# First raw-Bass version of the fused pre-LayerNorm masked graph-attention kernel: staging prologue, hi/lo float32r matmuls, and a hand-synchronised five-engine software pipeline over 48 row blocks

A Trainium2 kernel in raw Bass, reviewed for correctness before it was run.

## The reference

~~~python
import numpy as np
import jax
import jax.numpy as jnp
def _softmax(x, axis=-1):
    return jax.nn.softmax(x, axis=axis)
def _gelu(x):
    return jax.nn.gelu(x, approximate=True)
def _silu(x):
    return jax.nn.silu(x)
def _sigmoid(x):
    return jax.nn.sigmoid(x)
def _layernorm(x, axis=-1, eps=1e-05):
    m = jnp.mean(x, axis=axis, keepdims=True)
    v = jnp.var(x, axis=axis, keepdims=True)
    return (x - m) / jnp.sqrt(v + eps)
def _scatter_add(tgt, idx, src, axis=0):
    return tgt.at[idx].add(src)
def _segment_sum(src, seg, n):
    return jax.ops.segment_sum(src, seg, n)
kernel_name = 'mk_adj_preln_d1_adj_r2_062b97'
def setup_inputs(seed: int=0):
    np.random.seed(seed)
    _w = jnp.asarray
    def _rec_inputs():
        import jax
        import jax.numpy as jnp
        _gk = jax.random.key(seed)
        x = -0.001003 + 1 * jax.random.normal(jax.random.fold_in(_gk, 1), (6144, 128), jnp.float32)
        _a = jax.random.bernoulli(jax.random.fold_in(_gk, 2), 0.00260417, (6144, 6144))
        adj = _a.astype(jnp.int32)
        return (x, adj)
    x, adj = _rec_inputs()
    def _L0_gnn_setup():
        import jax, jax.numpy as jnp
        import numpy as np
        M = 6144
        N = 6144
        D = 128
        TEMPERATURE = 0.07
        NEG_PAD = jnp.float32(-2 ** 32 + 1)
        key = jax.random.key(seed)
        k1, k2, k3, k4 = jax.random.split(key, 4)
        xx_anchor = jax.random.normal(k1, (M, D), dtype=jnp.float32)
        inp = jax.random.normal(k2, (N, D), dtype=jnp.float32)
        adj = (jax.random.uniform(k3, (M, N)) < 0.002).astype(jnp.int32)
        limit = jnp.sqrt(6.0 / (D + D)).astype(jnp.float32)
        weight = jax.random.uniform(k4, (D, D), minval=-limit, maxval=limit, dtype=jnp.float32)
        return {'xx_anchor': xx_anchor, 'input': inp, 'adj': adj, 'weight': weight}
    _L0_gnn_all = _L0_gnn_setup()
    _L0_gnn_in = {k: v for k, v in _L0_gnn_all.items() if k in ('input', 'weight')}
    del _L0_gnn_all
    return {'x': x, 'adj': adj, 'L0_gnn_input': _L0_gnn_in['input'], 'L0_gnn_weight': _L0_gnn_in['weight']}
def reference(x, adj, L0_gnn_input, L0_gnn_weight):
    import jax
    import jax.numpy as jnp
    def _L0_gnn_ref(xx_anchor, input, adj, weight):
        import jax, jax.numpy as jnp
        import numpy as np
        M = 6144
        N = 6144
        D = 128
        TEMPERATURE = 0.07
        NEG_PAD = jnp.float32(-2 ** 32 + 1)
        anchor_adj = jnp.einsum('md,de,ne->mn', xx_anchor, weight, input)
        scores = jnp.where(adj > 0, anchor_adj, NEG_PAD)
        atten = jax.nn.softmax(scores / TEMPERATURE, axis=1)
        return atten @ input
    h = jnp.maximum(_layernorm(x, axis=-1), 0.0)
    x = x + _L0_gnn_ref(h, L0_gnn_input, adj, L0_gnn_weight)
    return x
_drawn_inputs = setup_inputs
def setup_inputs(seed=0):
    import zlib
    import numpy as np
    out = dict(_drawn_inputs(seed))
    spreads = {}
    factors = {}
    for name, (base, spread) in spreads.items():
        noise = np.random.default_rng([zlib.crc32(name.encode()), seed]).standard_normal(out[name].shape)
        drawn = base * np.exp(spread * noise) if base else spread * noise
        out[name] = jnp.asarray(drawn.astype(out[name].dtype))
    for name, factor in factors.items():
        out[name] = (out[name] * factor).astype(out[name].dtype)
    return out
~~~

## The kernel

A first version; none has passed the check yet.

The kernel normalises and rectifies x, projects it through the weight, scores it against all 6144 inputs, masks by adjacency, applies softmax, multiplies by the inputs and adds x. V and its transpose stay resident in SBUF as float32r hi/lo pairs, so that fast matmuls keep close to fp32 accuracy. Each row block's probability transposes and value products trail its scores by 14 and 16 steps, which keeps TensorE fed while the other engines mask, exponentiate and split. All ordering is by explicit semaphores, and the middle row blocks run in per-engine `Fori` loops.

~~~python
from contextlib import ExitStack
import concourse.bass as bass
from concourse import mybir
ALU = mybir.AluOpType
ACT = mybir.ActivationFunctionType
AX_X = mybir.AxisListType.X
F32 = mybir.dt.float32
F32R = mybir.dt.float32r
BF16 = mybir.dt.bfloat16
I32 = mybir.dt.int32
P = 128
BANK = 512
UNIT = 2 * BANK
TEMPERATURE = 0.07
EPS = 1e-5
MASKED = -(2.0 ** 100)
LOWEST = -3.0e38
ADJ_RING = 4
MASK_RING = 3
PT_RING = 4
def gnn_attention(nc, x, adj, inp, weight, out):
    M, D = x.shape
    N = inp.shape[0]
    RB = M // P
    CH = N // P
    UNITS = N // UNIT
    STEPS = N // BANK
    CPS = BANK // P
    T_LAG = STEPS + 2
    PV_LAG = T_LAG + 2
    assert D == P and M % (2 * P) == 0 and N % UNIT == 0
    assert STEPS % PT_RING == 0 and UNITS % MASK_RING == 0 and 2 * UNITS % ADJ_RING == 0
    with ExitStack() as ctx:
        def sb(name, shape, dt):
            return ctx.enter_context(nc.sbuf_tensor(name, shape, dt))
        def psum(name, shape, dt):
            return ctx.enter_context(nc.psum_tensor(name, shape, dt))
        def sem(name):
            return ctx.enter_context(nc.semaphore(name))
        v_hilo = sb("v_hilo", [P, CH, 2, D], F32R)
        vt_hi = sb("vt_hi", [P, N], F32R)
        vt_lo = sb("vt_lo", [P, N], F32R)
        probs = sb("probs", [P, 2, N], F32)
        adj_in = sb("adj_in", [P, ADJ_RING, UNIT], I32)
        mask_add = sb("mask_add", [P, MASK_RING, UNIT], BF16)
        pt_hi = sb("pt_hi", [P, PT_RING, BANK], F32R)
        pt_lo = sb("pt_lo", [P, PT_RING, BANK], F32R)
        w_sb = sb("w_sb", [P, D], F32)
        ident = sb("ident", [P, P], F32)
        x_ln = sb("x_ln", [P, 2, D], F32)
        x_res = sb("x_res", [P, 2, D], F32)
        h_norm = sb("h_norm", [P, D], F32)
        h_t = sb("h_t", [P, P], F32)
        q_full = sb("q_full", [P, P], F32)
        q_hi = sb("q_hi", [P, 2, P], F32R)
        q_lo = sb("q_lo", [P, 2, P], F32R)
        stats = sb("stats", [P, RB, 6], F32)
        mean = sb("mean", [P, RB], F32)
        rstd = sb("rstd", [P, RB], F32)
        stat_a = sb("stat_a", [P, RB], F32)
        stat_b = sb("stat_b", [P, RB], F32)
        unit_max = sb("unit_max", [P, 2, UNITS], F32)
        neg_max = sb("neg_max", [P, 2], F32)
        unit_sum = sb("unit_sum", [P, 2, UNITS], F32)
        row_sum = sb("row_sum", [P, 2], F32)
        inv_sum = sb("inv_sum", [P, 2], F32)
        out_part = sb("out_part", [P, D], F32)
        out_sb = sb("out_sb", [P, 2, D], F32)
        ps_scores = psum("ps_scores", [P, 2, UNIT], F32)
        ps_pt = psum("ps_pt", [P, 2, BANK], F32)
        ps_out = psum("ps_out", [P, 2, 2 * D], F32)
        ps_q = psum("ps_q", [P, BANK], F32)
        v_loaded = [sem(f"v_loaded{u}") for u in range(UNITS)]
        x_loaded = [sem(f"x_loaded{u}") for u in range(2)]
        w_loaded = sem("w_loaded")
        x_ln_loaded = [sem(f"x_ln_loaded{s}") for s in range(2)]
        x_res_loaded = [sem(f"x_res_loaded{s}") for s in range(2)]
        adj_loaded = [sem(f"adj_loaded{s}") for s in range(ADJ_RING)]
        out_stored = [sem(f"out_stored{s}") for s in range(2)]
        ident_zeroed = sem("ident_zeroed")
        ident_ready = sem("ident_ready")
        vt_ready = sem("vt_ready")
        vt_hi_done = sem("vt_hi_done")
        vt_lo_done = sem("vt_lo_done")
        v_hi_done = sem("v_hi_done")
        v_lo_done = sem("v_lo_done")
        stat_step = sem("stat_step")
        var_ready = sem("var_ready")
        std_ready = sem("std_ready")
        rstd_ready = sem("rstd_ready")
        norm_done = sem("norm_done")
        ht_ready = sem("ht_ready")
        relu_done = sem("relu_done")
        q_ready = sem("q_ready")
        q_scaled = sem("q_scaled")
        q_lo_done = sem("q_lo_done")
        mask_ready = sem("mask_ready")
        scores_ready = sem("scores_ready")
        masked_done = sem("masked_done")
        max_ready = sem("max_ready")
        exp_done = sem("exp_done")
        pt_ready = sem("pt_ready")
        pt_hi_done = sem("pt_hi_done")
        pt_lo_done = sem("pt_lo_done")
        pv_done = sem("pv_done")
        sum_ready = sem("sum_ready")
        inv_ready = sem("inv_ready")
        part_ready = sem("part_ready")
        out_ready = sem("out_ready")
        block = ctx.enter_context(nc.Block())
        def tile_behind(i, par, k, lag):
            t = STEPS + k - lag
            if t >= 0:
                return 2 * i + par - 1, (par + 1) % 2, t
            return 2 * i + par - 2, par, t + STEPS
        def exists(i, rb):
            return not isinstance(i, int) or 0 <= rb < RB
        def rows(i, par, shift=0):
            if isinstance(i, int):
                return slice((2 * i + par + shift) * P, (2 * i + par + shift + 1) * P)
            return bass.ds(i * (2 * P) + (par + shift) * P, P)
        @block.sync
        def _(sp):
            v_stage = probs[:, 1, :].rearrange("p (c d) -> p c d", d=D)
            x_stage = probs[:, 0, :].rearrange("p (c d) -> p c d", d=D)
            v_dram = inp.rearrange("(c p) d -> p c d", p=P)
            x_dram = x.rearrange("(c p) d -> p c d", p=P)
            cu = CH // UNITS
            for u in range(UNITS):
                sp.dma_start(v_stage[:, u * cu:(u + 1) * cu, :],
                             v_dram[:, u * cu:(u + 1) * cu, :]).then_inc(v_loaded[u], 16)
            hx = RB // 2
            for u in range(2):
                sp.dma_start(x_stage[:, u * hx:(u + 1) * hx, :],
                             x_dram[:, u * hx:(u + 1) * hx, :]).then_inc(x_loaded[u], 16)
            sp.dma_start(x_ln[:, 0, :], x[0:P, :]).then_inc(x_ln_loaded[0], 16)
            sp.dma_start(w_sb[:], weight).then_inc(w_loaded, 16)
            def row_block(i, par):
                r = 2 * i + par
                if exists(i, r):
                    for u in range(UNITS):
                        slot = (UNITS * par + u) % ADJ_RING
                        if not isinstance(i, int) or UNITS * r + u >= ADJ_RING:
                            sp.wait_ge(mask_ready, UNITS * r + u - ADJ_RING + 1)
                        sp.dma_start(adj_in[:, slot, :],
                                     adj[rows(i, par), u * UNIT:(u + 1) * UNIT]).then_inc(adj_loaded[slot], 16)
                        if u == 0 and exists(i, r + 1) and not (isinstance(i, int) and r + 1 >= RB):
                            if not isinstance(i, int) or r >= 1:
                                sp.wait_ge(norm_done, r)
                            load_x_ln(i, par)
                        if u == 2:
                            store_and_reload(i, par)
                else:
                    store_and_reload(i, par)
            def load_x_ln(i, par):
                sp.dma_start(x_ln[:, (par + 1) % 2, :],
                             x[rows(i, par, 1), :]).then_inc(x_ln_loaded[(par + 1) % 2], 16)
            def store_and_reload(i, par):
                r = 2 * i + par
                if exists(i, r - 3):
                    sp.wait_ge(out_ready, r - 2)
                    sp.dma_start(out[rows(i, par, -3), :],
                                 out_sb[:, (par + 1) % 2, :]).then_inc(out_stored[(par + 1) % 2], 16)
                if exists(i, r - 1):
                    sp.dma_start(x_res[:, (par + 1) % 2, :],
                                 x[rows(i, par, -1), :]).then_inc(x_res_loaded[(par + 1) % 2], 16)
            row_block(0, 0)
            row_block(0, 1)
            row_block(1, 0)
            row_block(1, 1)
            with sp.Fori(2, RB // 2 - 1) as i:
                row_block(i, 0)
                row_block(i, 1)
            row_block(RB // 2 - 1, 0)
            row_block(RB // 2 - 1, 1)
            row_block(RB // 2, 0)
            sp.wait_ge(out_ready, RB - 1)
            sp.dma_start(out[(RB - 2) * P:(RB - 1) * P, :], out_sb[:, 0, :]).then_inc(out_stored[0], 16)
            sp.wait_ge(out_ready, RB)
            sp.dma_start(out[(RB - 1) * P:RB * P, :], out_sb[:, 1, :]).then_inc(out_stored[1], 16)
            sp.wait_ge(out_stored[0], 16 * (RB // 2))
            sp.wait_ge(out_stored[1], 16 * (RB // 2))
        @block.gpsimd
        def _(pool):
            nc.gpsimd.memset(ident[:], 0.0).then_inc(ident_zeroed, 1)
            pool.wait_ge(ident_zeroed, 1)
            nc.gpsimd.affine_select(out=ident[:], in_=ident[:], compare_op=ALU.not_equal, fill=1.0,
                                    base=0, pattern=[[-1, P]], channel_multiplier=1).then_inc(ident_ready, 1)
            def normalise(b, par, first):
                if first:
                    pool.wait_ge(rstd_ready, 1)
                    pool.wait_ge(x_ln_loaded[0], 16)
                else:
                    pool.wait_ge(x_ln_loaded[par], 16 * ((b - par) // 2 + 1) if isinstance(b, int) else load_count[0])
                    pool.wait_ge(ht_ready, b)
                col = slice(b, b + 1) if isinstance(b, int) else bass.ds(b, 1)
                nc.gpsimd.tensor_scalar(h_norm[:], x_ln[:, par, :], mean[:, col], rstd[:, col],
                                        ALU.subtract, ALU.mult).then_inc(norm_done, 1)
            load_count = [None]
            def split_q(b, par):
                pool.wait_ge(q_scaled, 2 * b + 2)
                nc.gpsimd.tensor_tensor(q_lo[:, par, :], q_full[:], q_hi[:, par, :].bitcast(F32),
                                        ALU.subtract).then_inc(q_lo_done, 1)
            def row_block(i, par):
                r = 2 * i + par
                if not exists(i, r):
                    return
                for u in range(UNITS):
                    slot = (UNITS * par + u) % ADJ_RING
                    pool.wait_ge(adj_loaded[slot], 16 * (i * (2 * UNITS // ADJ_RING) + (UNITS * par + u) // ADJ_RING + 1))
                    if not isinstance(i, int) or UNITS * r + u >= MASK_RING:
                        pool.wait_ge(masked_done, UNITS * r + u - MASK_RING + 1)
                    nc.gpsimd.tensor_scalar(mask_add[:, u % MASK_RING, :], adj_in[:, slot, :], 0.0, MASKED,
                                            ALU.is_le, ALU.mult).then_inc(mask_ready, 1)
                    if u == 0 and exists(i, r + 1):
                        load_count[0] = 16 * (i + 1 + par)
                        normalise(r + 1, (par + 1) % 2, False)
                    if u == 3 and exists(i, r + 1):
                        split_q(r + 1, (par + 1) % 2)
            normalise(0, 0, True)
            split_q(0, 0)
            for u in range(UNITS):
                cu = CH // UNITS
                pool.wait_ge(v_hi_done, u + 1)
                nc.gpsimd.tensor_tensor(
                    v_hilo[:, u * cu:(u + 1) * cu, 1, :],
                    probs[:, 1, u * UNIT:(u + 1) * UNIT].rearrange("p (c d) -> p c d", d=D),
                    v_hilo[:, u * cu:(u + 1) * cu, 0, :].bitcast(F32), ALU.subtract).then_inc(v_lo_done, 1)
            row_block(0, 0)
            row_block(0, 1)
            with pool.Fori(1, RB // 2 - 1) as i:
                row_block(i, 0)
                row_block(i, 1)
            row_block(RB // 2 - 1, 0)
            row_block(RB // 2 - 1, 1)
        @block.tensor
        def _(pe):
            pe.wait_ge(ident_ready, 1)
            for u in range(UNITS):
                pe.wait_ge(v_loaded[u], 16)
                if u >= 2:
                    pe.wait_ge(vt_lo_done, u - 1)
                for c in range(UNIT // P):
                    last = nc.tensor.transpose(ps_scores[:, u % 2, c * P:(c + 1) * P],
                                               probs[:, 1, u * UNIT + c * P:u * UNIT + (c + 1) * P], ident[:])
                last.then_inc(vt_ready, 1)
            def transpose_h(b):
                pe.wait_ge(norm_done, b + 1)
                nc.tensor.transpose(ps_q[:, 0:P], h_norm[:], ident[:]).then_inc(ht_ready, 1)
            def project_q(b):
                pe.wait_ge(relu_done, b + 1)
                nc.tensor.matmul(ps_q[:, P:2 * P], w_sb[:], h_t[:], start=True, stop=True).then_inc(q_ready, 1)
            def scores(i, par, k):
                r, u = 2 * i + par, k // 2
                if k == 0:
                    pe.wait_ge(q_lo_done, r + 1)
                if k % 2 == 0 and (not isinstance(i, int) or UNITS * r + u >= 2):
                    pe.wait_ge(masked_done, UNITS * r + u - 1)
                dst = ps_scores[:, u % 2, (k % 2) * BANK:(k % 2 + 1) * BANK]
                cols = slice(k * BANK, (k + 1) * BANK)
                nc.tensor.matmul(dst, q_hi[:, par, :], vt_hi[:, cols], start=True, stop=False)
                nc.tensor.matmul(dst, q_hi[:, par, :], vt_lo[:, cols], start=False, stop=False)
                last = nc.tensor.matmul(dst, q_lo[:, par, :], vt_hi[:, cols], start=False, stop=True)
                if k % 2 == 1:
                    last.then_inc(scores_ready, 1)
            def transpose_probs(rb, par, t):
                if t % 2 == 0:
                    pe.wait_ge(exp_done, UNITS * rb + t // 2 + 1)
                if not isinstance(rb, int) or STEPS * rb + t >= 2:
                    pe.wait_ge(pt_lo_done, STEPS * rb + t - 1)
                for c in range(CPS):
                    last = nc.tensor.transpose(ps_pt[:, t % 2, c * P:(c + 1) * P],
                                               probs[:, par, t * BANK + c * P:t * BANK + (c + 1) * P], ident[:])
                last.then_inc(pt_ready, 1)
            def times_v(rb, par, t):
                if t == 0 and (not isinstance(rb, int) or rb >= 2):
                    pe.wait_ge(out_ready, rb - 1)
                pe.wait_ge(pt_lo_done, STEPS * rb + t + 1)
                for c in range(CPS):
                    ch = t * CPS + c
                    cols = slice(c * P, (c + 1) * P)
                    nc.tensor.matmul(ps_out[:, par, :], pt_hi[:, t % PT_RING, cols], v_hilo[:, ch, :, :],
                                     start=(ch == 0), stop=False)
                    last = nc.tensor.matmul(ps_out[:, par, 0:D], pt_lo[:, t % PT_RING, cols], v_hilo[:, ch, 0, :],
                                            start=False, stop=(ch == CH - 1))
                last.then_inc(pv_done, 1)
            def row_block(i, par):
                r = 2 * i + par
                for k in range(STEPS):
                    if exists(i, r):
                        scores(i, par, k)
                    rb, tpar, t = tile_behind(i, par, k, T_LAG)
                    if exists(i, rb):
                        transpose_probs(rb, tpar, t)
                    if k == 3 and exists(i, r + 1):
                        transpose_h(r + 1)
                    if k == 5 and exists(i, r + 1):
                        project_q(r + 1)
                    rb, tpar, t = tile_behind(i, par, k, PV_LAG)
                    if exists(i, rb):
                        times_v(rb, tpar, t)
            transpose_h(0)
            pe.wait_ge(w_loaded, 16)
            project_q(0)
            pe.wait_ge(vt_lo_done, UNITS)
            row_block(0, 0)
            pe.wait_ge(v_lo_done, UNITS)
            row_block(0, 1)
            with pe.Fori(1, RB // 2 - 1) as i:
                row_block(i, 0)
                row_block(i, 1)
            row_block(RB // 2 - 1, 0)
            row_block(RB // 2 - 1, 1)
            row_block(RB // 2, 0)
            row_block(RB // 2, 1)
        @block.scalar
        def _(act):
            for u in range(UNITS):
                act.wait_ge(vt_ready, u + 1)
                nc.scalar.copy(vt_hi[:, u * UNIT:(u + 1) * UNIT], ps_scores[:, u % 2, :]).then_inc(vt_hi_done, 1)
            act.wait_ge(var_ready, 1)
            nc.scalar.activation(stat_b[:], stat_a[:], ACT.Sqrt).then_inc(std_ready, 1)
            def relu_h(b):
                act.wait_ge(ht_ready, b + 1)
                if not isinstance(b, int) or b >= 1:
                    act.wait_ge(q_ready, b)
                nc.scalar.activation(h_t[:], ps_q[:, 0:P], ACT.Relu).then_inc(relu_done, 1)
            def scale_q(b, par):
                act.wait_ge(q_ready, b + 1)
                if not isinstance(b, int) or b >= 1:
                    act.wait_ge(q_lo_done, b)
                nc.scalar.mul(q_full[:], ps_q[:, P:2 * P], 1.0 / TEMPERATURE).then_inc(q_scaled, 1)
                if not isinstance(b, int) or b >= 2:
                    act.wait_ge(scores_ready, UNITS * b - UNITS)
                nc.scalar.mul(q_hi[:, par, :], ps_q[:, P:2 * P], 1.0 / TEMPERATURE).then_inc(q_scaled, 1)
            def split_hi(rb, t):
                act.wait_ge(pt_ready, STEPS * rb + t + 1)
                if not isinstance(rb, int) or STEPS * rb + t >= PT_RING:
                    act.wait_ge(pv_done, STEPS * rb + t - PT_RING + 1)
                nc.scalar.copy(pt_hi[:, t % PT_RING, :], ps_pt[:, t % 2, :]).then_inc(pt_hi_done, 1)
            def exponent(rb, par, u):
                if u == 0:
                    act.wait_ge(max_ready, rb + 1)
                    if not isinstance(rb, int) or rb >= 2:
                        act.wait_ge(sum_ready, rb - 1)
                piece = probs[:, par, u * UNIT:(u + 1) * UNIT]
                nc.scalar.activation(piece, piece, ACT.Exp, bias=neg_max[:, par:par + 1], scale=1.0,
                                     accum_out=unit_sum[:, par, u:u + 1]).then_inc(exp_done, 1)
            def row_block(i, par):
                r = 2 * i + par
                for k in range(STEPS):
                    rb, _, t = tile_behind(i, par, k, T_LAG)
                    if exists(i, rb):
                        split_hi(rb, t)
                    if k % 2 == 0 and exists(i, r - 1):
                        exponent(r - 1, (par + 1) % 2, k // 2)
                    if k == 4 and exists(i, r + 1):
                        relu_h(r + 1)
                    if k == 6 and exists(i, r + 1):
                        scale_q(r + 1, (par + 1) % 2)
            relu_h(0)
            scale_q(0, 0)
            for u in range(UNITS):
                cu = CH // UNITS
                act.wait_ge(v_loaded[u], 16)
                nc.scalar.copy(v_hilo[:, u * cu:(u + 1) * cu, 0, :],
                               probs[:, 1, u * UNIT:(u + 1) * UNIT].rearrange("p (c d) -> p c d", d=D)
                               ).then_inc(v_hi_done, 1)
            row_block(0, 0)
            row_block(0, 1)
            with act.Fori(1, RB // 2 - 1) as i:
                row_block(i, 0)
                row_block(i, 1)
            row_block(RB // 2 - 1, 0)
            row_block(RB // 2 - 1, 1)
            row_block(RB // 2, 0)
            row_block(RB // 2, 1)
        @block.vector
        def _(dve):
            for u in range(UNITS):
                dve.wait_ge(vt_hi_done, u + 1)
                cols = slice(u * UNIT, (u + 1) * UNIT)
                nc.vector.tensor_tensor(vt_lo[:, cols], ps_scores[:, u % 2, :], vt_hi[:, cols].bitcast(F32),
                                        ALU.subtract).then_inc(vt_lo_done, 1)
            for b in range(RB):
                if b % (RB // 2) == 0:
                    dve.wait_ge(x_loaded[b // (RB // 2)], 16)
                last = nc.vector.bn_stats(stats[:, b, :], probs[:, 0, b * D:(b + 1) * D])
            last.then_inc(stat_step, 1)
            dve.wait_ge(stat_step, 1)
            mean_even, mean_odd = stats[:, :, 1], stats[:, :, 4]
            nc.vector.tensor_tensor(mean[:], mean_even, mean_odd, ALU.add)
            nc.vector.tensor_tensor(stat_a[:], mean_even, mean_odd, ALU.subtract)
            nc.vector.tensor_tensor(stat_b[:], stats[:, :, 2], stats[:, :, 5], ALU.add).then_inc(stat_step, 1)
            dve.wait_ge(stat_step, 2)
            nc.vector.tensor_scalar(mean[:], mean[:], 0.5, None, ALU.mult)
            nc.vector.tensor_tensor(stat_a[:], stat_a[:], stat_a[:], ALU.mult)
            nc.vector.tensor_scalar(stat_b[:], stat_b[:], 1.0 / D, EPS, ALU.mult, ALU.add).then_inc(stat_step, 1)
            dve.wait_ge(stat_step, 3)
            nc.vector.scalar_tensor_tensor(out=stat_a[:], in0=stat_a[:], scalar=0.25, in1=stat_b[:],
                                           op0=ALU.mult, op1=ALU.add).then_inc(var_ready, 1)
            dve.wait_ge(std_ready, 1)
            nc.vector.reciprocal(rstd[:], stat_b[:]).then_inc(rstd_ready, 1)
            def add_mask(i, par, u):
                r = 2 * i + par
                dve.wait_ge(scores_ready, UNITS * r + u + 1)
                dve.wait_ge(mask_ready, UNITS * r + u + 1)
                if not isinstance(i, int) or r >= 2:
                    dve.wait_ge(pt_ready, STEPS * (r - 2) + 2 * u + 2)
                nc.vector.tensor_tensor_reduce(
                    out=probs[:, par, u * UNIT:(u + 1) * UNIT], in0=ps_scores[:, u % 2, :],
                    in1=mask_add[:, u % MASK_RING, :], scale=1.0, scalar=LOWEST, op0=ALU.add, op1=ALU.max,
                    accum_out=unit_max[:, par, u:u + 1]).then_inc(masked_done, 1)
            def row_max(i, par):
                r = 2 * i + par
                dve.wait_ge(masked_done, UNITS * r + UNITS)
                if not isinstance(i, int) or r >= 2:
                    dve.wait_ge(exp_done, UNITS * (r - 1))
                nc.vector.tensor_reduce(neg_max[:, par:par + 1], unit_max[:, par, :], AX_X, ALU.max,
                                        negate=True).then_inc(max_ready, 1)
            def split_lo(rb, t):
                dve.wait_ge(pt_hi_done, STEPS * rb + t + 1)
                nc.vector.tensor_tensor(pt_lo[:, t % PT_RING, :], ps_pt[:, t % 2, :],
                                        pt_hi[:, t % PT_RING, :].bitcast(F32), ALU.subtract).then_inc(pt_lo_done, 1)
            def invert_sum(rb, par):
                dve.wait_ge(exp_done, UNITS * rb + UNITS)
                nc.vector.reduce_sum(row_sum[:, par:par + 1], unit_sum[:, par, :], AX_X).then_inc(sum_ready, 1)
                dve.wait_ge(sum_ready, rb + 1)
                nc.vector.reciprocal(inv_sum[:, par:par + 1], row_sum[:, par:par + 1]).then_inc(inv_ready, 1)
            def finish(i, rb, par):
                dve.wait_ge(pv_done, STEPS * rb + STEPS)
                dve.wait_ge(inv_ready, rb + 1)
                dve.wait_ge(x_res_loaded[par], 16 * i)
                nc.vector.scalar_tensor_tensor(out=out_part[:], in0=ps_out[:, par, D:2 * D],
                                               scalar=inv_sum[:, par:par + 1], in1=x_res[:, par, :],
                                               op0=ALU.mult, op1=ALU.add).then_inc(part_ready, 1)
                dve.wait_ge(part_ready, rb + 1)
                if not isinstance(i, int) or rb >= 2:
                    dve.wait_ge(out_stored[par], 16 * (i - 1))
                nc.vector.scalar_tensor_tensor(out=out_sb[:, par, :], in0=ps_out[:, par, 0:D],
                                               scalar=inv_sum[:, par:par + 1], in1=out_part[:],
                                               op0=ALU.mult, op1=ALU.add).then_inc(out_ready, 1)
            def row_block(i, par):
                r = 2 * i + par
                for k in range(STEPS):
                    rb, _, t = tile_behind(i, par, k, T_LAG)
                    if exists(i, rb):
                        split_lo(rb, t)
                    if k % 2 == 1 and exists(i, r):
                        add_mask(i, par, k // 2)
                    if k == 2 and exists(i, r - 2):
                        invert_sum(r - 2, par)
                    if k == 5 and exists(i, r - 2):
                        finish(i, r - 2, par)
                if exists(i, r):
                    row_max(i, par)
            row_block(0, 0)
            dve.wait_ge(v_lo_done, UNITS)
            row_block(0, 1)
            with dve.Fori(1, RB // 2 - 1) as i:
                row_block(i, 0)
                row_block(i, 1)
            row_block(RB // 2 - 1, 0)
            row_block(RB // 2 - 1, 1)
            row_block(RB // 2, 0)
            row_block(RB // 2, 1)
def kernel(x, adj, L0_gnn_input, L0_gnn_weight):
    import numpy as np
    import concourse.bacc as bacc
    from concourse.bass_utils import run_bass_kernel_spmd
    nc = bacc.Bacc("TRN2", target_bir_lowering=False, num_devices=1)
    arrays, args = {}, []
    for name, a in (("x", x), ("adj", adj), ("v", L0_gnn_input), ("w", L0_gnn_weight)):
        a = np.ascontiguousarray(a)
        arrays[name] = a
        args.append(nc.dram_tensor(name, a.shape, mybir.dt.from_np(a.dtype), kind="ExternalInput").ap())
    y = nc.dram_tensor("y", x.shape, mybir.dt.float32, kind="ExternalOutput").ap()
    gnn_attention(nc, *args, y)
    r = run_bass_kernel_spmd(nc, [arrays], core_ids=[0])
    return r.results[0]["y"]
~~~

## The check

The check is the build for the chip, then a run in the instruction-level simulator with its race detector on. The run must end, and the outputs must be finite and agree with the reference within bounds. The ways it can end:

A. it passes
B. a data race: two accesses to the same memory (SBUF, PSUM or DRAM) that nothing orders, a PSUM bank conflict among them
C. a semaphore race: a wait that different increments can meet, or an increment or clear that is not ordered with a wait and can change what the wait sees
D. deadlock or hang: instructions wait on each other for ever, whether the build finds the cycle, the simulator stops, or the run times out
E. NaN or inf turns up in an output or on the way
F. wrong values: finite, but they differ from the reference by more than the check allows
G. a read of memory that was never written or still holds another tile's data, or an access out of bounds
H. the build refuses the kernel: no space, an operand or instruction that the hardware rules do not allow, or a check of the builder such as low-precision accumulation
I. the chip stops the program with an error

## The review, before the run

Constants: RB=48, UNITS=6, STEPS=12, T_LAG=14, PV_LAG=16.

**Space.** The SBUF tensors total 196,600 bytes per partition, about 192 KiB, against roughly 208 KiB usable. PSUM is exactly full: `ps_scores` 4 banks, `ps_pt` 2, `ps_out` 1, `ps_q` 1.

**`ps_out` (least trusted).** `[P, 2, 2 * D]` in F32 is 2 KiB, so both parities share one bank.
- In row block r, PE runs `times_v(r-2, 8..11)` at k=0..3 and `times_v(r-1, k-4)` from k=4. DVE runs `finish(i, r - 2, par)` at k=5.
- The guard `pe.wait_ge(out_ready, rb - 1)` with rb=r-1 asks for out_ready >= r-2. That means `finish(r-3)` is done, which protects the same half only.
- The other PE guard is `pt_lo_done`. DVE issues `split_lo(r-1, 0..3)` at k=2..5, all before `finish(r-2)`, so tiles 0..3 can pass without it. Tile 0 is forced to be earlier: `split_lo(r-1, 3)` needs transposes that PE issues after it. Tile 4 needs the split at DVE k=6, so it is forced to be later.
- Tiles 1..3 are unordered with `finish(r-2)`. PE writes one half of the bank while DVE reads the other half on the same partitions.
- In time, `finish` follows a split and a 1024-column mask add, about when PE reaches `times_v(r-1, 2)`. Overlap is likely in most row blocks.
- The Trainium skill's "PSUM — Partial Sum Buffer" counts a TensorE write against a VectorE read in one bank and quadrant as a collision even at disjoint columns.
- Accumulation is safe: groups run one after another, and `start` clears bits, not data.

**Other PSUM.**
- `ps_scores`: slot u%2 is two whole banks. PE waits for masked_done >= 6r+u-1, so unit idx-2 has been read. The prologue uses `vt_lo_done, u - 1` likewise.
- `ps_pt`: one bank per slot. Reuse waits for pt_lo_done of tile T-2, and ACT reads before DVE through `pt_hi_done`.
- `ps_q`: shared by h-transposed and q, but ordered. `transpose_h(r+1)` follows `scores(r, 0)`, which waited on `q_lo_done` and hence on both scaled reads. `project_q` waits on `relu_done`.

**SBUF rings.**
- `adj_in`: 12 uses per i is a multiple of 4. The pool count 16*(3i+(6par+u)//4+1) matches, and SP reloads after mask idx-4.
- `mask_add`: 6%3=0, and reuse waits on masked_done idx-2.
- `pt_hi` and `pt_lo`: ACT waits for pv_done of tile T-4. DVE inherits that wait through `pt_hi_done`.
- `probs`: add_mask waits for pt_ready of the same unit in r-2. Staged V is protected by `dve.wait_ge(v_lo_done, UNITS)`. Staged x is consumed by DVE before it overwrites it.
- `q_hi`: scores_ready >= 6b-6 covers block b-2.
- `x_ln`: SP waits for norm_done >= r. Load counts 16(i+1+par) match b=r+1.
- `x_res` and `out_sb`: 16*i and 16*(i-1) match the load and store counts. The final totals are 16*24 per slot.

**Deadlock.** Pool's `split_q(r+1)` after mask 3 needs ACT k=6, which needs PE k=5 and k=6, which need masks 0 and 1; that closes. SP's out_ready >= r-2 needs DVE row r-1 at k=5, whose adjacency is already issued. The tails r=48 and 49 drain tiles 10..11, `finish(46)` and `finish(47)`.

**Semaphores.** Each counter has one incrementing engine, or one DMA in flight per slot. Same-engine read-after-write pairs carry waits (`stat_step`, `sum_ready`, `part_ready`).

**Numerics.** Mask -2^100 is exact in bf16 and absorbs any score, so an empty row becomes uniform as in the reference. The hi/lo products drop only lo*lo. The bn_stats merge assumes fields 2 and 5 are count times variance.

**Build.** Doubtful points are the `[P,256]` output against the `[P,2,128]` moving operand, register-offset scalar pointers in `normalise`, and float32r operand rules. None is visibly refused.

Chances: A 15%, B 54%, C 2%, D 4%, E 2%, F 5%, G 2%, H 14%, I 2%.

Forecast: B

## The result

The version failed with a data race.

~~~text
PsumBankConflict: PSUM bank conflict (core 0): DVE READ(ps_out) and the earlier PE WRITE(ps_out) both use PSUM bank 6, partitions 0-31, and nothing orders them: the earlier instruction is PE instruction #337 and engine DVE is only synchronized with PE instructions through #313. Two engines may not access one 2048-byte PSUM bank within the same 32-partition quadrant at the same time, reads included and whether or not their bytes overlap (here partitions 0-127 on PE and 0-127 on DVE): the bank is one single-ported RAM per partition and the hardware does not arbitrate. On trn2 the NEFF runs to completion and NRT reports TRAINIUM_NC_ERROR_TYPE_PSUM_COLLISION (NRT_EXEC_COMPLETED_WITH_ERR, code 1004), a colliding read can return corrupted data and a colliding Activation or DVE write is mostly dropped; measured for every pairing of a PE write, an Activation read or write and a DVE read or write in one block, clean across quadrants and across banks. Order the two with a semaphore wait, or put them on different banks. (neuron-cc's scheduler fences such pairs, in a pass concourse does not run; Tile serializes the accesses to each PSUM bank.)
Prior Instruction I-1021 :  PE Matmult out=[dt.float32@ps_out_set+256:[[512, 128], [1, 128]]] in=[dt.float32r@v_hilo_set+2816:[[12288, 128], [1, 128]], dt.float32r@pt_lo_set+1408:[[2048, 128], [1, 128]]] start_tensor_calc=False stop_tensor_calc=False tile_size=(128, 128) tile_position=(0, 0)  update:S[pv_done]++1
Current Instruction I-2704 : DVE TensorScalarPtr wait:S[x_res_loaded0]>=R[DVE_tmp_2701] out=[dt.float32@out_part_set:[[128, 128], [1, 128]]] in=[dt.float32@ps_out_set+128:[[512, 128], [1, 128]], dt.float32@inv_sum_set:[[2, 128], [1, 1]], dt.float32@x_res_set:[[256, 128], [1, 128]]] op0=AluOpType.mult reverse0=False op1=AluOpType.add reverse1=False apply_transpose=False is_tensor_scalar_addr=False is_scalar_tensor_tensor=True is_tensor_tensor_scan=False negate_second_output=False  update:S[part_ready]++1
~~~

## The repair

A later version passed the same check. Against the failing version:

~~~diff
--- before.py
+++ after.py
@@ -55,8 +55,8 @@
         q_hi = sb("q_hi", [P, 2, P], F32R)
         q_lo = sb("q_lo", [P, 2, P], F32R)
         stats = sb("stats", [P, RB, 6], F32)
-        mean = sb("mean", [P, RB], F32)
-        rstd = sb("rstd", [P, RB], F32)
+        moments = sb("moments", [P, RB, 2], F32)
+        block_moments = sb("block_moments", [P, 2], F32)
         stat_a = sb("stat_a", [P, RB], F32)
         stat_b = sb("stat_b", [P, RB], F32)
         unit_max = sb("unit_max", [P, 2, UNITS], F32)
@@ -68,8 +68,11 @@
         out_sb = sb("out_sb", [P, 2, D], F32)
         ps_scores = psum("ps_scores", [P, 2, UNIT], F32)
         ps_pt = psum("ps_pt", [P, 2, BANK], F32)
-        ps_out = psum("ps_out", [P, 2, 2 * D], F32)
-        ps_q = psum("ps_q", [P, BANK], F32)
+        ps_out = psum("ps_out", [P, 2, BANK], F32)
+        def ps_ht(b_par):
+            return ps_out[:, (b_par + 1) % 2, 0:P]
+        def ps_q(b_par):
+            return ps_out[:, (b_par + 1) % 2, P:2 * P]
         v_loaded = [sem(f"v_loaded{u}") for u in range(UNITS)]
         x_loaded = [sem(f"x_loaded{u}") for u in range(2)]
         w_loaded = sem("w_loaded")
@@ -88,6 +91,7 @@
         var_ready = sem("var_ready")
         std_ready = sem("std_ready")
         rstd_ready = sem("rstd_ready")
+        moments_picked = sem("moments_picked")
         norm_done = sem("norm_done")
         ht_ready = sem("ht_ready")
         relu_done = sem("relu_done")
@@ -107,6 +111,7 @@
         inv_ready = sem("inv_ready")
         part_ready = sem("part_ready")
         out_ready = sem("out_ready")
+        waits_taken = {e: sem(f"waits_taken_{e.name}") for e in (mybir.EngineType.DVE, mybir.EngineType.Pool)}
         block = ctx.enter_context(nc.Block())
         def tile_behind(i, par, k, lag):
             t = STEPS + k - lag
@@ -119,6 +124,8 @@
             if isinstance(i, int):
                 return slice((2 * i + par + shift) * P, (2 * i + par + shift + 1) * P)
             return bass.ds(i * (2 * P) + (par + shift) * P, P)
+        def hold_sequencer(eng):
+            eng.sem_inc(waits_taken[eng.engine], 1)
         @block.sync
         def _(sp):
             v_stage = probs[:, 1, :].rearrange("p (c d) -> p c d", d=D)
@@ -189,12 +196,20 @@
             def normalise(b, par, first):
                 if first:
                     pool.wait_ge(rstd_ready, 1)
+                    cols = slice(0, 1)
+                else:
+                    pool.wait_ge(norm_done, b)
+                    cols = bass.ds(b, 1)
+                nc.gpsimd.tensor_copy(block_moments[:], moments[:, cols, :].rearrange("p a b -> p (a b)")
+                                      ).then_inc(moments_picked, 1)
+                pool.wait_ge(moments_picked, b + 1)
+                if first:
                     pool.wait_ge(x_ln_loaded[0], 16)
                 else:
-                    pool.wait_ge(x_ln_loaded[par], 16 * ((b - par) // 2 + 1) if isinstance(b, int) else load_count[0])
+                    pool.wait_ge(x_ln_loaded[par], load_count[0])
                     pool.wait_ge(ht_ready, b)
-                col = slice(b, b + 1) if isinstance(b, int) else bass.ds(b, 1)
-                nc.gpsimd.tensor_scalar(h_norm[:], x_ln[:, par, :], mean[:, col], rstd[:, col],
+                hold_sequencer(pool)
+                nc.gpsimd.tensor_scalar(h_norm[:], x_ln[:, par, :], block_moments[:, 0:1], block_moments[:, 1:2],
                                         ALU.subtract, ALU.mult).then_inc(norm_done, 1)
             load_count = [None]
             def split_q(b, par):
@@ -210,12 +225,13 @@
                     pool.wait_ge(adj_loaded[slot], 16 * (i * (2 * UNITS // ADJ_RING) + (UNITS * par + u) // ADJ_RING + 1))
                     if not isinstance(i, int) or UNITS * r + u >= MASK_RING:
                         pool.wait_ge(masked_done, UNITS * r + u - MASK_RING + 1)
+                    hold_sequencer(pool)
                     nc.gpsimd.tensor_scalar(mask_add[:, u % MASK_RING, :], adj_in[:, slot, :], 0.0, MASKED,
                                             ALU.is_le, ALU.mult).then_inc(mask_ready, 1)
                     if u == 0 and exists(i, r + 1):
                         load_count[0] = 16 * (i + 1 + par)
                         normalise(r + 1, (par + 1) % 2, False)
-                    if u == 3 and exists(i, r + 1):
+                    if u == UNITS - 1 and exists(i, r + 1):
                         split_q(r + 1, (par + 1) % 2)
             normalise(0, 0, True)
             split_q(0, 0)
@@ -244,12 +260,14 @@
                     last = nc.tensor.transpose(ps_scores[:, u % 2, c * P:(c + 1) * P],
                                                probs[:, 1, u * UNIT + c * P:u * UNIT + (c + 1) * P], ident[:])
                 last.then_inc(vt_ready, 1)
-            def transpose_h(b):
+            def transpose_h(b, par):
+                if not isinstance(b, int) or b >= 3:
+                    pe.wait_ge(out_ready, b - 2)
                 pe.wait_ge(norm_done, b + 1)
-                nc.tensor.transpose(ps_q[:, 0:P], h_norm[:], ident[:]).then_inc(ht_ready, 1)
-            def project_q(b):
+                nc.tensor.transpose(ps_ht(par), h_norm[:], ident[:]).then_inc(ht_ready, 1)
+            def project_q(b, par):
                 pe.wait_ge(relu_done, b + 1)
-                nc.tensor.matmul(ps_q[:, P:2 * P], w_sb[:], h_t[:], start=True, stop=True).then_inc(q_ready, 1)
+                nc.tensor.matmul(ps_q(par), w_sb[:], h_t[:], start=True, stop=True).then_inc(q_ready, 1)
             def scores(i, par, k):
                 r, u = 2 * i + par, k // 2
                 if k == 0:
@@ -279,7 +297,7 @@
                 for c in range(CPS):
                     ch = t * CPS + c
                     cols = slice(c * P, (c + 1) * P)
-                    nc.tensor.matmul(ps_out[:, par, :], pt_hi[:, t % PT_RING, cols], v_hilo[:, ch, :, :],
+                    nc.tensor.matmul(ps_out[:, par, 0:2 * D], pt_hi[:, t % PT_RING, cols], v_hilo[:, ch, :, :],
                                      start=(ch == 0), stop=False)
                     last = nc.tensor.matmul(ps_out[:, par, 0:D], pt_lo[:, t % PT_RING, cols], v_hilo[:, ch, 0, :],
                                             start=False, stop=(ch == CH - 1))
@@ -292,16 +310,16 @@
                     rb, tpar, t = tile_behind(i, par, k, T_LAG)
                     if exists(i, rb):
                         transpose_probs(rb, tpar, t)
-                    if k == 3 and exists(i, r + 1):
-                        transpose_h(r + 1)
-                    if k == 5 and exists(i, r + 1):
-                        project_q(r + 1)
+                    if k == 7 and exists(i, r + 1):
+                        transpose_h(r + 1, (par + 1) % 2)
+                    if k == 9 and exists(i, r + 1):
+                        project_q(r + 1, (par + 1) % 2)
                     rb, tpar, t = tile_behind(i, par, k, PV_LAG)
                     if exists(i, rb):
                         times_v(rb, tpar, t)
-            transpose_h(0)
+            transpose_h(0, 0)
             pe.wait_ge(w_loaded, 16)
-            project_q(0)
+            project_q(0, 0)
             pe.wait_ge(vt_lo_done, UNITS)
             row_block(0, 0)
             pe.wait_ge(v_lo_done, UNITS)
@@ -320,19 +338,19 @@
                 nc.scalar.copy(vt_hi[:, u * UNIT:(u + 1) * UNIT], ps_scores[:, u % 2, :]).then_inc(vt_hi_done, 1)
             act.wait_ge(var_ready, 1)
             nc.scalar.activation(stat_b[:], stat_a[:], ACT.Sqrt).then_inc(std_ready, 1)
-            def relu_h(b):
+            def relu_h(b, par):
                 act.wait_ge(ht_ready, b + 1)
                 if not isinstance(b, int) or b >= 1:
                     act.wait_ge(q_ready, b)
-                nc.scalar.activation(h_t[:], ps_q[:, 0:P], ACT.Relu).then_inc(relu_done, 1)
+                nc.scalar.activation(h_t[:], ps_ht(par), ACT.Relu).then_inc(relu_done, 1)
             def scale_q(b, par):
                 act.wait_ge(q_ready, b + 1)
                 if not isinstance(b, int) or b >= 1:
                     act.wait_ge(q_lo_done, b)
-                nc.scalar.mul(q_full[:], ps_q[:, P:2 * P], 1.0 / TEMPERATURE).then_inc(q_scaled, 1)
+                nc.scalar.mul(q_full[:], ps_q(par), 1.0 / TEMPERATURE).then_inc(q_scaled, 1)
                 if not isinstance(b, int) or b >= 2:
                     act.wait_ge(scores_ready, UNITS * b - UNITS)
-                nc.scalar.mul(q_hi[:, par, :], ps_q[:, P:2 * P], 1.0 / TEMPERATURE).then_inc(q_scaled, 1)
+                nc.scalar.mul(q_hi[:, par, :], ps_q(par), 1.0 / TEMPERATURE).then_inc(q_scaled, 1)
             def split_hi(rb, t):
                 act.wait_ge(pt_ready, STEPS * rb + t + 1)
                 if not isinstance(rb, int) or STEPS * rb + t >= PT_RING:
@@ -354,11 +372,11 @@
                         split_hi(rb, t)
                     if k % 2 == 0 and exists(i, r - 1):
                         exponent(r - 1, (par + 1) % 2, k // 2)
-                    if k == 4 and exists(i, r + 1):
-                        relu_h(r + 1)
-                    if k == 6 and exists(i, r + 1):
+                    if k == 8 and exists(i, r + 1):
+                        relu_h(r + 1, (par + 1) % 2)
+                    if k == 10 and exists(i, r + 1):
                         scale_q(r + 1, (par + 1) % 2)
-            relu_h(0)
+            relu_h(0, 0)
             scale_q(0, 0)
             for u in range(UNITS):
                 cu = CH // UNITS
@@ -389,24 +407,25 @@
             last.then_inc(stat_step, 1)
             dve.wait_ge(stat_step, 1)
             mean_even, mean_odd = stats[:, :, 1], stats[:, :, 4]
-            nc.vector.tensor_tensor(mean[:], mean_even, mean_odd, ALU.add)
+            nc.vector.tensor_tensor(moments[:, :, 0], mean_even, mean_odd, ALU.add)
             nc.vector.tensor_tensor(stat_a[:], mean_even, mean_odd, ALU.subtract)
             nc.vector.tensor_tensor(stat_b[:], stats[:, :, 2], stats[:, :, 5], ALU.add).then_inc(stat_step, 1)
             dve.wait_ge(stat_step, 2)
-            nc.vector.tensor_scalar(mean[:], mean[:], 0.5, None, ALU.mult)
+            nc.vector.tensor_scalar(moments[:, :, 0], moments[:, :, 0], 0.5, None, ALU.mult)
             nc.vector.tensor_tensor(stat_a[:], stat_a[:], stat_a[:], ALU.mult)
             nc.vector.tensor_scalar(stat_b[:], stat_b[:], 1.0 / D, EPS, ALU.mult, ALU.add).then_inc(stat_step, 1)
             dve.wait_ge(stat_step, 3)
             nc.vector.scalar_tensor_tensor(out=stat_a[:], in0=stat_a[:], scalar=0.25, in1=stat_b[:],
                                            op0=ALU.mult, op1=ALU.add).then_inc(var_ready, 1)
             dve.wait_ge(std_ready, 1)
-            nc.vector.reciprocal(rstd[:], stat_b[:]).then_inc(rstd_ready, 1)
+            nc.vector.reciprocal(moments[:, :, 1], stat_b[:]).then_inc(rstd_ready, 1)
             def add_mask(i, par, u):
                 r = 2 * i + par
                 dve.wait_ge(scores_ready, UNITS * r + u + 1)
                 dve.wait_ge(mask_ready, UNITS * r + u + 1)
                 if not isinstance(i, int) or r >= 2:
                     dve.wait_ge(pt_ready, STEPS * (r - 2) + 2 * u + 2)
+                hold_sequencer(dve)
                 nc.vector.tensor_tensor_reduce(
                     out=probs[:, par, u * UNIT:(u + 1) * UNIT], in0=ps_scores[:, u % 2, :],
                     in1=mask_add[:, u % MASK_RING, :], scale=1.0, scalar=LOWEST, op0=ALU.add, op1=ALU.max,
~~~

## Why

**Fault.** `ps_out = psum("ps_out", [P, 2, 2 * D], F32)` gives each parity 256 fp32 columns. Both parities together fill exactly one 2 KiB bank. After four banks of `ps_scores` and two of `ps_pt`, that is bank 6, the bank in the message. The two halves are treated as independent buffers, but PE fills one while DVE reads the other on the same 128 partitions.

**Decoding the message.**
- The DVE read at `ps_out_set+128` with `x_res_loaded0` is the first instruction of `finish` for parity 0.
- The PE write at `ps_out_set+256` is parity 1.
- `v_hilo_set+2816` is chunk 2816/256 = 11, and `pt_lo_set+1408` is 2·512 + 3·128. So the write is the last matmul of `times_v` for t=2.

**Counting PE instructions**, one per transpose or matmul:
- The prologue has 48 + 2 = 50, `row_block(0, 0)` 36 + 2, and `row_block(0, 1)` 36 + 40 + 2 + 64. Together that is 230.
- In loop trip i=1, par 0 (r=2), steps k=0..4 end at 245, 260, 275, 291 and 306.
- At k=5 come three score matmuls (#309), four transposes of tile 3 of block 1 (#313), `project_q`, and `times_v(1, 1)` (#322).
- At k=6 come three score matmuls, four transposes and `times_v(1, 2)`, which ends at #337.

Both numbers in the message fit. DVE is ordered through #313 because `split_lo(1, 3)` waits on `pt_hi_done`, which follows `pt_ready` of tile 3. `finish(i, r - 2, par)` at DVE k=5 adds no later PE wait, since `pv_done` for block 0 was reached at PE k=3.

In the other direction, PE's k=6 needs `masked_done` 14 and `pt_lo_done` 15. DVE supplies both by its k=4. The guard `pe.wait_ge(out_ready, rb - 1)` protects the same half from an older block and says nothing of the other half. So nothing orders #337 with the read.

**What removes it.** `ps_out = psum("ps_out", [P, 2, BANK], F32)` gives each parity its own bank. `finish(r-2)` then reads bank `par` while `times_v(r-1)` writes the other bank. This is a cure, because the two parities no longer share a bank.

PSUM was already full (4 + 2 + 1 + 1), so `ps_q` had to give up its bank. `ps_ht` and `ps_q` become columns of the `ps_out` bank of the opposite parity. These further edits go with it:
- `pe.wait_ge(out_ready, b - 2)` makes `transpose_h(r+1)` wait for `finish(r-2)`, the last reader of that bank.
- PE's steps move from 3 and 5 to 7 and 9, and ACT's from 4 and 6 to 8 and 10. At the old k=3, `transpose_h` precedes `times_v(r-2, 11)` in PE's code. PE would wait there for `finish(r-2)`, which waits for the `pv_done` of that later `times_v`: a deadlock (not run).
- The bank's next `times_v(r, 0)` comes after `scores` for r+1 waits on `q_lo_done`, hence after ACT's reads.
- `ps_out[:, par, 0:2 * D]` only keeps the old extent.

Moving `split_q` to `u == UNITS - 1` follows the later schedule; whether it is required is not settled.

**Unrelated to this fault.** `moments`, `block_moments` and `moments_picked` change how LayerNorm statistics reach Pool. `hold_sequencer` and `waits_taken` add increments before some Pool and DVE instructions. Neither touches `ps_out`. Whether they were needed is not shown, nor whether the bank change alone would have passed.

A stronger guard alone is delicate. `out_ready >= rb` at t=0 would hold PE at k=4, before the k=5 scores and transposes that DVE needs to reach `finish` (not run).

## On a chip

It is likely to do harm on a chip. The Trainium skill's "PSUM — Partial Sum Buffer" reports, from trn2 measurements, that a TensorE write overlapping a VectorE read in one bank and quadrant ends the run with status 1004 and mostly gives the reader wrong data, even at disjoint columns. Here that reader is `finish`, so output rows are likely to be corrupted where the two really overlap in time.

## The review in hindsight

The forecast and the cause were both right. The deciding step was to size the tensor in banks ("`[P, 2, 2 * D]` in F32 is 2 KiB, so both parities share one bank") and then ask which waits connect the two halves.

Working out the window from both sides, "Tiles 1..3 are unordered with `finish(r-2)`", is borne out. Tile 0 of block 1 ends at PE #306, inside the #313 that DVE had observed, and the reported write belongs to tile 2. The timing guess of "about when PE reaches `times_v(r-1, 2)`" is consistent with the reported pair, though the message gives no times.

Reading `rb - 1` as the same half of an older block was essential. A reader who took that guard as protecting the whole tensor would have passed over the fault.

## What to carry to other kernels

When a PSUM tensor is double-buffered, compute the bytes of each buffer: two halves of one 2 KiB bank are one resource, however disjoint their columns. For each engine pair on that bank and quadrant, list the waits in both directions and find the window in which neither side has observed the other. When PSUM is full and a buffer must move into another's bank, give it a wait on that bank's last reader, check that the bank's next write is ordered after the moved buffer's last reader, and check that no accumulation group is open there when a `start` matmul clears the bank's bits. Then check that each wait stands after the instructions that the awaited reader itself depends on.
